# A change to a kernel

A Trainium2 kernel in raw Bass. Each change is traced through the code before it is run; then its result is given, and at the end why.

## The inputs

From the reference program:

~~~python
kernel_name = 'mk_xattn_seq_d4_seqx_r8_c907c8'
~~~

The reference program's inputs, by name, type and shape:

~~~text
x: float32 [1, 1024, 128]
ctx_1024: float32 [1, 6404, 128]
itok_BxS2_4_31999: int32 [1, 6404]
ctxb_2048x64: float32 [1, 6404, 64]
mask_BxS_ff1: float32 [1, 1024]
mask_BxS2_ik0: int32 [1, 6404]
L0_xattn_Wq: float32 [128, 128]
L0_xattn_bq: float32 [128]
L0_xattn_Wk: float32 [128, 128]
L0_xattn_bk: float32 [128]
L0_xattn_Wv: float32 [128, 128]
L0_xattn_bv: float32 [128]
L0_xattn_Wg: float32 [256, 128]
L0_xattn_bg: float32 [128]
L1_xattn_ln1_g: float32 [128]
L1_xattn_ln1_b: float32 [128]
L1_xattn_ln2_g: float32 [128]
L1_xattn_ln2_b: float32 [128]
L1_xattn_ln3_g: float32 [128]
L1_xattn_ln3_b: float32 [128]
L1_xattn_Wq_s: float32 [128, 128]
L1_xattn_Wk_s: float32 [128, 128]
L1_xattn_Wv_s: float32 [128, 128]
L1_xattn_proj_s_w: float32 [128, 128]
L1_xattn_proj_s_b: float32 [128]
L1_xattn_Wq_c: float32 [128, 128]
L1_xattn_Wk_c: float32 [128, 128]
L1_xattn_Wv_c: float32 [128, 128]
L1_xattn_proj_c_w: float32 [128, 128]
L1_xattn_proj_c_b: float32 [128]
L1_xattn_w1: float32 [128, 512]
L1_xattn_b1: float32 [512]
L1_xattn_w2: float32 [512, 128]
L1_xattn_b2: float32 [128]
L2_xattn_Wq: float32 [128, 1024]
L2_xattn_bq: float32 [1024]
L2_xattn_Wk: float32 [128, 1024]
L2_xattn_bk: float32 [1024]
L2_xattn_Wv: float32 [128, 1024]
L2_xattn_bv: float32 [1024]
L2_xattn_Wo: float32 [1024, 128]
L2_xattn_bo: float32 [128]
L2_xattn_gamma: float32 [128]
L2_xattn_beta: float32 [128]
L3_xattn_A: float32 [64, 64]
L3_xattn_Bmat: float32 [128, 64]
L3_xattn_Cmat: float32 [64, 128]
L3_xattn_W_in: float32 [128, 128]
L3_xattn_b_in: float32 [128]
L3_xattn_W_qkv: float32 [384, 128]
L3_xattn_b_qkv: float32 [384]
L3_xattn_W_o: float32 [128, 128]
L3_xattn_b_o: float32 [128]
L3_xattn_W_prog: float32 [128, 64]
L3_xattn_b_prog: float32 [128]
L3_xattn_g1: float32 [128]
L3_xattn_beta1: float32 [128]
L3_xattn_g2: float32 [128]
L3_xattn_beta2: float32 [128]
~~~

## The kernel

This version passes the check below. Parts that the changes do not touch are left out, as marked.

~~~python
from contextlib import ExitStack
import concourse.bass as bass
from concourse import mybir
F32 = mybir.dt.float32
F32R = mybir.dt.float32r
I32 = mybir.dt.int32
ACT = mybir.ActivationFunctionType
ALU = mybir.AluOpType
AX = mybir.AxisListType
P = 128
D = 128
NQ = 1024
QT = NQ // P
HALF = NQ // 2
NK = 6404
KT = -(-NK // P)
KPAD = KT * P
FULL = NK // P
TAIL = NK - FULL * P
CHUNK = 512
# ... lines 21 to 25 left out
class Machine:
    def __init__(self, nc, ctx):
        self.nc, self.ctx, self.counts = nc, ctx, {}
        self.scores = [self.psum(f"scores{i}", [P, NQ]) for i in range(2)]
        self.work = [self.psum(f"work{i}", [P, CHUNK]) for i in range(2)]
# ... lines 31 to 37 left out
    def sb(self, name, shape, dt=F32, ctx=None):
        return (ctx or self.ctx).enter_context(self.nc.sbuf_tensor(name, shape, dt))
    def psum(self, name, shape):
        return self.ctx.enter_context(self.nc.psum_tensor(name, shape, F32))
    def sem(self, name):
        return self.ctx.enter_context(self.nc.semaphore(name))
    def shared(self, name, total):
        if name not in self.counts:
            self.counts[name] = [self.sem(name), 0]
        sem, before = self.counts[name]
        self.counts[name][1] += total
        return sem, before
def constants(m):
    nc = m.nc
    made = m.sem("constants_made")
    with nc.Block() as block:
        @block.gpsimd
        def _(pool):
            nc.gpsimd.memset(m.ident[:, :], 0.0).then_inc(made, 1)
            nc.gpsimd.memset(m.neg_ident[:, :], 0.0).then_inc(made, 1)
            nc.gpsimd.memset(m.ones[:, :], 1.0).then_inc(made, 1)
            pool.wait_ge(made, 3)
            for tile, value in ((m.ident, 1.0), (m.neg_ident, -1.0)):
                nc.gpsimd.affine_select(out=tile[:, :], in_=tile[:, :], compare_op=ALU.not_equal, fill=value,
                                        base=0, pattern=[[-1, P]], channel_multiplier=1).then_inc(made, 1)
            pool.wait_ge(made, 5)
def load_rows(m, tag, dram, rows, n, queue):
    full = n // P
    total = 16 * (len(chunks(full, 13)) + (n > full * P))
    loaded, count = m.shared("rows_loaded", total)
# ... lines 68 to 75 left out
def turn(m, tag, rows, out_t, n, gain=None, shift=None, dram=None):
# ... lines 77 to 81 left out
    with nc.Block() as block:
        @block.sync
        def _(sp):
            if dram is not None:
                loaded, count = load_rows(m, tag, dram, rows, n, sp)
                sp.wait_ge(loaded, count)
            sp.nop().then_inc(landed, 1)
        @block.tensor
        def _(pe):
            pe.wait_ge(landed, l0 + 1)
            for i, (a, w) in enumerate(parts):
                if i >= 2:
                    pe.wait_ge(copied, c0 + i - 1)
                for b, r in chunks(w, P):
                    last = nc.tensor.transpose(m.work[i % 2][:, b:b + r], rows[0:r, (a + b) // P, :],
                                               m.ident[0:r, 0:r])
                last.then_inc(turned, 1)
        @block.vector
        def _(dve):
            for i, (a, w) in enumerate(parts):
                dve.wait_ge(turned, t0 + i + 1)
                if gain is None:
                    nc.vector.tensor_copy(out_t[:, a:a + w], m.work[i % 2][:, 0:w]).then_inc(copied, 1)
                else:
                    nc.vector.tensor_scalar(out_t[:, a:a + w], m.work[i % 2][:, 0:w], gain, shift,
                                            ALU.mult, ALU.add).then_inc(copied, 1)
            dve.wait_ge(copied, c0 + len(parts))
# ... lines 109 to 113 left out
    (got, g0), (rooted, r0) = m.shared("stats", 2 + 2 * tiles), m.shared("stats_rooted", 1)
    (inverted, i0), (scaled, s0) = m.shared("stats_inverted", 1), m.shared("rows_scaled", tiles)
# ... lines 116 to 139 left out
            def _(act):
                act.wait_ge(got, g0 + 2 + 2 * tiles)
                nc.scalar.activation(root[:, :], mean_var[:, :, 1], ACT.Sqrt, bias=eps[:, :]).then_inc(rooted, 1)
                act.wait_ge(rooted, r0 + 1)
def load_columns(m, tag, pairs):
    nc = m.nc
    loaded, before = m.shared("small_loaded", 16 * len(pairs))
    with nc.Block() as block:
        @block.sync
        def _(sp):
            for dst, src in pairs:
                sp.dma_start(dst, src, allow_slow_non_contiguous=True).then_inc(loaded, 16)
            sp.wait_ge(loaded, before + 16 * len(pairs))
def column(v):
    return v.rearrange("(p a) -> p a", a=1)
def row(v):
    return v.rearrange("(a n) -> a n", a=1)
def gated_attention(m, w, scratch_ctx):
    nc = m.nc
    scale = float(D) ** -0.5
    with ExitStack() as ctx:
        sb = lambda name, shape, dt=F32: m.sb(name, shape, dt, ctx)
        wq, wk, wv = (sb(f"g_w{n}", [D, D]) for n in "qkv")
        wg = sb("g_wg", [D, 2, D])
        bq, bk = sb("g_bq", [D, 1]), sb("g_bk", [D, 1])
# ... lines 165 to 181 left out
        k_parts, q_parts = chunks(NK), chunks(NQ)
# ... lines 183 to 185 left out
        cleared, filled, rounded, freed, done = (m.sem(f"g_{s}") for s in
                                                 ("cleared", "filled", "rounded", "freed", "max_done"))
        with nc.Block() as block:
            @block.gpsimd
            def _(pool):
                nc.gpsimd.memset(k_a[:, NK:KPAD].bitcast(F32), 0.0).then_inc(cleared, 1)
                nc.gpsimd.memset(k_b[:, NK:KPAD].bitcast(F32), 0.0).then_inc(cleared, 1)
                nc.gpsimd.memset(first_row[:, :].bitcast(F32), 0.0).then_inc(cleared, 1)
                nc.gpsimd.memset(max_row[:, :].bitcast(F32), 0.0).then_inc(cleared, 1)
                pool.wait_ge(cleared, 4)
                nc.gpsimd.memset(first_row[0:1, :].bitcast(F32), 1.0).then_inc(cleared, 1)
                pool.wait_ge(cleared, 5)
# ... lines 198 to 234 left out
            def _(act):
                for i, (a, n) in enumerate(k_parts + q_parts):
                    act.wait_ge(filled, i + 1)
                    dst, bias = (k_a, bk) if i < nk else (q_a, bq)
                    nc.scalar.activation(dst[:, a:a + n], m.work[i % 2][:, 0:n], ACT.Identity,
                                         bias=bias[:, :]).then_inc(rounded, 1)
            @block.vector
            def _(dve):
                for i, (a, n) in enumerate(k_parts + q_parts):
                    dve.wait_ge(rounded, i + 1)
                    hi, lo, bias = (k_a, k_b, bk) if i < nk else (q_a, q_b, bq)
# ... lines 246 to 248 left out
                    nc.vector.scalar_tensor_tensor(out=lo[:, a:a + n], in0=m.work[i % 2][:, 0:n],
                                                   scalar=bias[:, :], in1=hi[:, a:a + n].bitcast(F32),
                                                   op0=ALU.add, op1=ALU.subtract).then_inc(freed, 1)
                u = nk + nq
                for t0, n in v_parts:
                    dve.wait_ge(filled, u + 1)
                    whole = min(n, FULL - t0)
# ... lines 256 to 262 left out
                    last.then_inc(freed, 1)
                    u += 1
                for j in range(QT):
                    for c, (a, n) in enumerate(k_parts):
                        dve.wait_ge(filled, u + 1)
                        nc.vector.reduce_max(part_max[:, j, c:c + 1], m.work[u % 2][:, 0:n], AX.X).then_inc(freed, 1)
                        u += 1
                    dve.wait_ge(freed, u)
                    nc.vector.reduce_max(query_max[:, j:j + 1], part_max[:, j, :], AX.X).then_inc(done, 1)
                dve.wait_ge(cleared, 5)
                for h, (a, n) in enumerate(q_parts):
                    dve.wait_ge(filled, u + 1)
                    nc.vector.tensor_copy(max_row[0:1, a:a + n], m.work[u % 2][0:1, 0:n]).then_inc(freed, 1)
                    u += 1
                dve.wait_ge(freed, u)
        scored, exped, added, out_copied = (m.sem(f"g_{s}") for s in ("scored", "exped", "added", "out_copied"))
        att_t, den = q_full, sb("g_den", [P, CHUNK])
        att_t = sb("g_att_t", [D, NQ])
        with nc.Block() as block:
            @block.tensor
            def _(pe):
# ... lines 284 to 295 left out
                def add(t):
# ... lines 297 to 305 left out
                    last.then_inc(added, 1)
# ... lines 307 to 312 left out
            def _(act):
                for t in range(KT):
                    act.wait_ge(scored, t + 1)
                    if t >= 3:
                        act.wait_ge(added, t - 2)
                    r = P if t < FULL else TAIL
                    nc.scalar.activation(probs[t % 3][0:r, :], m.scores[t % 2][0:r, :], ACT.Exp,
                                         scale=scale).then_inc(exped, 1)
            @block.vector
            def _(dve):
                dve.wait_ge(added, KT)
                for h in range(2):
                    nc.vector.tensor_copy(att_t[:, h * HALF:(h + 1) * HALF], m.sums[h][:, :]).then_inc(out_copied, 1)
                nc.vector.tensor_copy(den[0:64, :], m.work[0][0:64, :]).then_inc(out_copied, 1)
                dve.wait_ge(out_copied, 3)
        made, taken, link, gate_read, gate_exped = (m.sem(f"g_{s}") for s in
# ... lines 329 to 335 left out
        with nc.Block() as block:
            @block.tensor
            def _(pe):
# ... lines 339 to 341 left out
                for j in range(QT):
# ... lines 343 to 350 left out
                    nc.tensor.matmul(m.sums[j % 2][:, 0:D], q_full[:, q], wg[:, 0, :], start=True,
                                     stop=True).then_inc(made, 1)
            @block.vector
            def _(dve):
# ... lines 355 to 363 left out
                for j in range(QT):
                    dve.wait_ge(made, j + 1)
# ... lines 366 to 372 left out
                    nc.vector.tensor_tensor(gate[:, j, :], m.sums[j % 2][:, 0:D], gate[:, j, :],
                                            ALU.add).then_inc(taken, 1)
# ... lines 375 to 385 left out
            def _(act):
                act.wait_ge(gate_read, 1)
                nc.scalar.activation(gate[:, :, :], gate[:, :, :], ACT.Exp, scale=-1.0).then_inc(gate_exped, 1)
                act.wait_ge(gate_exped, 1)
class Heads:
    def __init__(self, tag, heads, d, keys, scale, causal=False, masked=False):
        self.tag, self.heads, self.d, self.keys, self.scale = tag, heads, d, keys, scale
        self.causal, self.masked = causal, masked
        self.wide = d == 64
        self.blocks = [0, 64] if self.wide else [0, 32, 64]
        self.max_at = 64 if self.wide else 96
        self.tiles = -(-keys // P)
        self.k_parts, self.q_parts = chunks(keys), chunks(NQ)
        self.v_parts = chunks(self.tiles, CHUNK // d if self.wide else 32)
        self.max_parts = [(j, c, a, n) for j in range(QT)
# ... lines 401 to 409 stand in the diff
        prep += [("row", i, a, n) for i, (a, n) in enumerate(self.q_parts)]
        self.prep_units = prep
    def rows(self, t):
        return min(P, self.keys - t * P)
    def first_query(self, t):
        return P * t if self.causal and t >= 2 else 0
    def last_chunk(self, j, c):
        return c == max(cc for jj, cc, _, _ in self.max_parts if jj == j)
def all_values(m, tag, dram, wv, key_t, v_all, keys):
# ... lines 419 to 421 left out
    made, taken, loaded = (m.sem(f"{tag}_v_{n}") for n in ("made", "taken", "loaded"))
    with nc.Block() as block:
        @block.sync
        def _(sp):
            sp.dma_start(wv[:, :], dram).then_inc(loaded, 16)
        @block.tensor
        def _(pe):
            pe.wait_ge(loaded, 16)
            for i, (a, n) in enumerate(parts):
                if i >= 2:
                    pe.wait_ge(taken, i)
                for t in range(a, a + n):
                    r = min(P, keys - t * P)
                    last = nc.tensor.matmul(m.work[i % 2][0:r, (t - a) * width:(t - a + 1) * width],
                                            key_t[:, t * P:t * P + r], wv[:, :], start=True, stop=True)
                last.then_inc(made, 1)
        @block.vector
        def _(dve):
            nc.vector.memset(v_all[:, tiles - 1, :], 0.0).then_inc(taken, 1)
            dve.wait_ge(taken, 1)
            for i, (a, n) in enumerate(parts):
                dve.wait_ge(made, i + 1)
                whole = min(n, keys // P - a)
                if whole:
                    last = nc.vector.tensor_copy(v_all[:, a:a + whole, :],
                                                 m.work[i % 2][:, 0:whole * width].rearrange("p (t w) -> p t w", w=width))
                if whole < n:
                    r = keys - (a + whole) * P
                    last = nc.vector.tensor_copy(v_all[0:r, a + whole, :],
# ... lines 451 to 459 stand in the diff
        k_s = [sb(f"k{i}", [P, keys_w], F32R) for i in range(2)]
        q_s = [sb(f"q{i}", [P, NQ], F32R) for i in range(2)]
        if s.wide:
            k2_s = [sb(f"k2{i}", [P, keys_w], F32R) for i in range(2)]
            q2_s = [sb(f"q2{i}", [P, NQ], F32R) for i in range(2)]
            qm_s = [sb(f"qm{i}", [P, NQ], F32R) for i in range(2)]
            passes = [(k_s, q_s), (k2_s, q2_s)]
            max_q, max_k, row_q = qm_s, k2_s, q2_s
            den_s = sb("den", [P, CHUNK])
            mask_int, mask_bias = sb("mask_int", [P, NT], I32), sb("mask_bias", [P, NT])
        else:
            passes = [(k_s, q_s)]
            max_q, max_k, row_q = q_s, k_s, q_s
# ... lines 473 to 484 stand in the diff
        query_max = sb("query_max", [P, QT])
        inv = sb("inv", [P, QT])
        sem = lambda name: m.sem(f"{tag}_{name}")
        cleared, mask_in, mask_done = sem("cleared"), sem("mask_in"), sem("mask_done")
        mask_zero, keys_in = sem("mask_zero"), sem("keys_in")
        staged, out_staged = ([sem(f"{n}staged{i}") for i in range(2)] for n in ("", "out_"))
        filled, rounded, freed = (sem(n) for n in ("filled", "rounded", "freed"))
        tile_max, max_done, inverted = sem("tile_max"), sem("max_done"), sem("inverted")
        scored, exped, added, acc_taken = (sem(n) for n in ("scored", "exped", "added", "acc_taken"))
        with nc.Block() as block:
            @block.gpsimd
            def _(pool):
                n = 0
                def put(value, ap):
                    nonlocal n
                    nc.gpsimd.memset(ap, value).then_inc(cleared, 1)
                    n += 1
                    pool.wait_ge(cleared, n)
                whole = s.keys // P
# ... lines 504 to 515 stand in the diff
                            put(1.0, wo_s[i][at:at + 1, D:D + 1])
                        put(1.0, k2_s[i][64:65, :].bitcast(F32))
                        put(1.0, qm_s[i][96:97, :].bitcast(F32))
# ... lines 519 to 533 stand in the diff
                    sp.wait_ge(mask_in, 16 * 8)
        if s.masked:
            with nc.Block() as block:
                @block.sync
                def _(sp):
                    whole = s.keys // P
                    sp.dma_start(mask_int[:, 0:whole], masks[0, 0:whole * P].rearrange("(t p) -> p t", p=P),
                                 allow_slow_non_contiguous=True).then_inc(keys_in, 16)
                    sp.dma_start(mask_int[0:s.rows(whole), whole:NT], column(masks[0, whole * P:s.keys]),
                                 allow_slow_non_contiguous=True).then_inc(keys_in, 16)
# ... lines 544 to 549 left out
                def _(dve):
                    for i, (a, n) in enumerate(chunks(s.keys, NQ)):
                        dve.wait_ge(mask_in, 16 * (i + 1))
                        for b in range(2):
                            last = nc.vector.tensor_scalar(k2_s[b][96:97, a:a + n], probs[i % 2][96:97, 0:n].bitcast(I32),
                                                           0.0, MASKED, ALU.is_equal, ALU.mult)
                        last.then_inc(mask_done, 1)
                    dve.wait_ge(keys_in, 32)
                    nc.vector.tensor_scalar(mask_bias[:, :], mask_int[:, :], 0.0, NEVER, ALU.is_equal,
                                            ALU.mult).then_inc(mask_done, 1)
# ... lines 560 to 568 stand in the diff
        U = len(s.out_units) + len(s.prep_units)
        UP = len(s.prep_units)
        first_out = len(s.out_units)
        def unit_base(h):
            return UP if isinstance(h, int) and h == 0 else 2 * UP + (h - 1) * U
        def step_units(h_is_first, has_next):
            units = ([] if h_is_first else s.out_units) + (s.prep_units if has_next is not None else [])
            slots = [[] for _ in range(NT)]
            for u, unit in enumerate(units):
# ... lines 578 to 584 left out
            with engine.Fori(0, (H - 2) // 2) as i:
                step(2 * i + 1, 1, False, i + 2)
                step(2 * i + 2, 0, False, i + 2)
            step(H - 1, 1, False, None)
            finish()
        with nc.Block() as block:
            @block.sync
# ... lines 592 to 605 stand in the diff
                                     w["Wo"][bass.ds(h * d, d), :]).then_inc(out_staged[par], 16)
                stage(0, 0)
# ... lines 608 to 618 stand in the diff
                with sp.Fori(0, (H - 4) // 2) as i:
                    step(2 * i + 1, 1, True)
                    step(2 * i + 2, 0, True)
                step(H - 3, 1, True)
                step(H - 2, 0, False)
                for par in range(2):
                    sp.wait_ge(staged[par], 16 * stage_dmas * (H // 2))
                    sp.wait_ge(out_staged[par], 16 * out_dmas * (H // 2))
            @block.tensor
            def _(pe):
                def fill(unit, base, u, par, h, nth=0):
                    kind, i, a, n = unit
                    bank = work[u % NW]
                    if u >= NW:
                        pe.wait_ge(freed, base + u - NW + 1)
                    if kind == "out":
                        if i == 0:
                            pe.wait_ge(out_staged[par], 16 * out_dmas * nth)
# ... lines 637 to 649 left out
                    elif kind == "k":
                        if i == 0:
                            pe.wait_ge(staged[par], 16 * stage_dmas * nth)
                        last = nc.tensor.matmul(bank[:, 0:n], wk_s[par][:, :], key_t[:, a:a + n], start=True, stop=True)
                    elif kind == "q":
                        last = nc.tensor.matmul(bank[:, 0:n], wq_s[par][:, :], query_t[:, a:a + n], start=True, stop=True)
                    elif kind == "v":
                        for t in range(a, a + n):
                            r = s.rows(t)
                            last = nc.tensor.matmul(bank[0:r, (t - a) * d:(t - a + 1) * d], key_t[:, t * P:t * P + r],
                                                    wv_s[par][:, :], start=True, stop=True)
# ... lines 661 to 667 stand in the diff
                        if edge:
                            last = nc.tensor.matmul(bank[:, n - P:n], m.ident[:, :], masks["later_key"][:, :],
                                                    start=False, stop=True)
                    else:
                        if i == 0:
                            pe.wait_ge(max_done, QT * (h + 1))
                        for c in range(4):
# ... lines 675 to 678 left out
                def score(h, par, t, half):
                    prev = prev_user(t, 2)
                    first = half == (1 if s.first_query(t) >= HALF else 0)
                    if first and not (isinstance(h, int) and h == 0 and prev < 0):
                        pe.wait_ge(exped, h * NT + prev + 1)
# ... lines 684 to 699 left out
                def add(h, par, t, part):
                    if part == 0:
                        pe.wait_ge(exped, h * NT + t + 1)
                        if t == 0 and not (isinstance(h, int) and h == 0):
                            pe.wait_ge(acc_taken, h)
                    if part < 2:
# ... lines 706 to 716 left out
                        else:
                            at = 64 * half + 32 * (t % 2)
                            last = nc.tensor.matmul(m.sums[0][at:at + 32, o], v_s[par][:, t, :], p,
                                                    start=(t < 2), stop=ends)
                    else:
                        for half in range(2):
                            at = 64 * half + 32 * (t % 2)
# ... lines 724 to 726 left out
                    if part == (2 if s.wide else 1):
                        last.then_inc(added, 1)
# ... lines 729 to 731 left out
                def step(h, par, is_first, has_next):
                    base = unit_base(h)
                    slots = step_units(is_first, has_next)
                    pe.wait_ge(freed, base)
# ... lines 736 to 746 left out
                def finish():
                    base = unit_base(H - 1) + first_out
# ... lines 749 to 751 left out
            @block.scalar
            def _(act):
                def split_count(h):
                    return s.n_split * h
                def take(unit, base, u, par, h):
                    kind, i, a, n = unit
                    if kind not in "kq":
# ... lines 759 to 768 stand in the diff
                    for u, unit in enumerate(s.prep_units):
                        take(unit, 0, u, 0, 0)
                def step(h, par, is_first, has_next):
                    base = unit_base(h)
                    slots = step_units(is_first, has_next)
                    for t in range(NT):
                        act.wait_ge(scored, h * NT + t + 1)
                        prev = prev_user(t, s.n_probs)
                        if not (isinstance(h, int) and h == 0 and prev < 0):
                            act.wait_ge(added, h * NT + prev + 1)
                        q0 = s.first_query(t)
                        nc.scalar.activation(probs[t % s.n_probs][:, q0:NQ], m.scores[t % 2][:, q0:NQ], ACT.Exp,
                                             bias=mask_bias[:, t:t + 1] if s.masked else 0.0,
# ... lines 782 to 784 left out
                    act.wait_ge(added, (h + 1) * NT)
                    if not is_first:
                        act.wait_ge(freed, base + first_out)
                    if s.wide:
                        nc.scalar.activation(den_s[:, :], m.sums[1][:, :], ACT.Copy)
                    nc.scalar.activation(acc_s[:, :], m.sums[0][:, :], ACT.Copy).then_inc(acc_taken, 1)
                run(act, prepare, step, lambda: None)
            @block.vector
            def _(dve):
                def take(unit, base, u, par, h):
                    kind, i, a, n = unit
                    bank = work[u % NW]
                    if kind in "kq":
# ... lines 798 to 812 stand in the diff
                        if whole:
                            last = nc.vector.tensor_copy(v_s[par][:, a:a + whole, 0:d],
                                                         bank[:, 0:whole * d].rearrange("p (t d) -> p t d", d=d))
                        if whole < n:
                            r = s.rows(a + whole)
                            last = nc.vector.tensor_copy(v_s[par][0:r, a + whole, 0:d],
                                                         bank[0:r, whole * d:(whole + 1) * d])
# ... lines 820 to 825 stand in the diff
                        last = nc.vector.tensor_copy(row_q[par][s.max_at:s.max_at + 1, a:a + n],
                                                     bank[s.max_at:s.max_at + 1, 0:n])
                    else:
                        dve.wait_ge(filled, base + u + 1)
                        g, j0 = len(a), a[0]
                        out = bank[:, 0:g * (D + 1)].rearrange("p (g n) -> p g n", n=D + 1)
                        nc.vector.reciprocal(inv[:, j0:j0 + g], out[:, :, D]).then_inc(inverted, 1)
# ... lines 833 to 837 left out
                    last.then_inc(freed, 1)
                    if kind == "max" and s.last_chunk(j, c):
                        dve.wait_ge(freed, base + u + 1)
# ... lines 841 to 844 left out
                def step(h, par, is_first, has_next):
                    base = unit_base(h)
# ... lines 847 to 852 left out
                def finish():
                    base = unit_base(H - 1) + first_out
                    for u, unit in enumerate(s.out_units):
                        take(unit, base, u, 1, H - 1)
                    dve.wait_ge(freed, base + first_out)
                run(dve, prepare, step, finish)
def add_row(m, tag, pieces, plain):
    nc = m.nc
    (spread, s0), (made, m0) = m.shared("row_spread", len(pieces) + 1), m.shared("row_made", 1)
    added, a0 = m.shared("row_added", QT)
    with ExitStack() as ctx:
        cols = m.sb(f"{tag}_cols", [P, max(1, len(pieces)), P], ctx=ctx)
        with nc.Block() as block:
            @block.tensor
            def _(pe):
                pe.wait_ge(spread, s0 + len(pieces) + 1)
                for i, (v, w) in enumerate(pieces):
                    nc.tensor.matmul(m.work[0][:, 0:D], cols[0:v.shape[0], i, :], w, start=(i == 0), stop=False)
                nc.tensor.matmul(m.work[0][:, 0:D], m.ones[0:1, :], plain, start=(not pieces),
                                 stop=True).then_inc(made, 1)
            @block.vector
            def _(dve):
# ... lines 875 to 878 left out
                dve.wait_ge(made, m0 + 1)
                for j in range(QT):
                    nc.vector.tensor_tensor(m.x[:, j, :], m.work[0][:, 0:D], m.x[:, j, :],
                                            ALU.add).then_inc(added, 1)
                dve.wait_ge(added, a0 + QT)
def feed_forward(m, w):
    nc = m.nc
    HID = 4
    with ExitStack() as ctx:
        sb = lambda name, shape, dt=F32: m.sb(name, shape, dt, ctx)
# ... lines 889 to 895 left out
        with nc.Block() as block:
# ... lines 897 to 914 left out
            def _(act):
                for n in range(2 * HID):
                    c, h = divmod(n, 2)
                    act.wait_ge(up, n + 1)
                    nc.scalar.activation(hid[:, c, h * HALF:(h + 1) * HALF], m.work[n % 2][:, :], ACT.Gelu,
                                         bias=b1[:, c:c + 1]).then_inc(gelu, 1)
            @block.vector
            def _(dve):
                for j in range(QT):
                    dve.wait_ge(down, j + 1)
                    nc.vector.tensor_tensor(m.x[:, j, :], m.sums[j % 2][:, 0:D], m.x[:, j, :],
                                            ALU.add).then_inc(taken, 1)
                    dve.wait_ge(taken, 2 * j + 1)
                    nc.vector.tensor_tensor(m.x[:, j, :], m.x[:, j, :], b2[:, :], ALU.add).then_inc(taken, 1)
                dve.wait_ge(taken, 2 * QT)
def copy_x(m, tag, dst):
    nc = m.nc
    done = m.sem(f"{tag}_done")
    with nc.Block() as block:
        @block.vector
        def _(dve):
            nc.vector.tensor_copy(dst[:, :, :], m.x[:, :, :]).then_inc(done, 1)
            dve.wait_ge(done, 1)
def normalized_queries(m, tag, gain, shift):
    with ExitStack() as ctx:
        rows = m.sb(f"{tag}_rows", [P, QT, D], ctx=ctx)
        cols = m.sb(f"{tag}_gs", [D, 2], ctx=ctx)
# ... lines 942 to 944 left out
def scan_layer(m, w, out):
# ... lines 946 to 948 left out
    with ExitStack() as ctx:
        sb = lambda name, shape, dt=F32: m.sb(name, shape, dt, ctx)
# ... lines 951 to 960 left out
        made, taken = m.sem("s_made"), m.sem("s_taken")
        with nc.Block() as block:
            @block.tensor
            def _(pe):
                nc.tensor.transpose(m.work[0][:, 0:D], w_in[:, :], m.ident[:, :]).then_inc(made, 1)
                nc.tensor.transpose(m.work[1][0:S, 0:S], a_nat[:, :], m.ident[0:S, 0:S]).then_inc(made, 1)
                pe.wait_ge(taken, 4)
                for h in range(2):
                    nc.tensor.matmul(m.work[h][:, :], w_in_t[:, :], m.x_t[:, h * HALF:(h + 1) * HALF], start=True,
                                     stop=True).then_inc(made, 1)
                for h in range(2):
                    pe.wait_ge(taken, 5 + h)
                    nc.tensor.matmul(m.sums[h][0:S, :], bmat[:, :], y_t[:, h * HALF:(h + 1) * HALF], start=True,
                                     stop=True).then_inc(made, 1)
                for h in range(2):
                    pe.wait_ge(taken, 7 + h)
                    nc.tensor.matmul(m.work[h][0:S, :], a_t[0:S, :], u_t[:, h * HALF:(h + 1) * HALF], start=True,
                                     stop=True).then_inc(made, 1)
# ... lines 979 to 1000 left out
        with nc.Block() as block:
            @block.tensor
            def _(pe):
                with pe.Fori(0, NQ // BLK) as b:
                    pe.wait_ge(u_ready, b + 1)
                    for i in range(BLK):
                        z = m.work[i % 2][0:S, 0:1]
                        if i >= 1:
                            pe.wait_ge(silu_done, b * BLK + i)
                        nc.tensor.matmul(z, a_t[:, :], h_blk[:, i:i + 1], start=True, stop=True).then_inc(summed, 1)
            @block.scalar
            def _(act):
                with act.Fori(0, NQ // BLK) as b:
                    act.wait_ge(u_ready, b + 1)
                    for i in range(BLK):
                        act.wait_ge(summed, b * BLK + i + 1)
                        nc.scalar.activation(h_blk[0:S, i + 1:i + 2], m.work[i % 2][0:S, 0:1], ACT.Silu,
                                             bias=au_blk[:, i:i + 1]).then_inc(silu_done, 1)
            @block.vector
            def _(dve):
                with dve.Fori(0, NQ // BLK) as b:
                    nc.vector.tensor_copy(au_blk[:, :], au_t[:, bass.ds(b * BLK, BLK)]).then_inc(u_ready, 1)
                    dve.wait_ge(silu_done, (b + 1) * BLK)
                    nc.vector.tensor_copy(h_t[:, bass.ds(b * BLK, BLK + 1)], h_blk[0:S, :]).then_inc(h_saved, 1)
                    dve.wait_ge(h_saved, 2 * b + 1)
                    nc.vector.tensor_copy(h_blk[0:S, 0:1], h_blk[0:S, BLK:BLK + 1]).then_inc(h_saved, 1)
                    dve.wait_ge(h_saved, 2 * b + 2)
        summed_s, put, added, stored = (m.sem(f"s_{n}") for n in ("states", "put", "added", "stored"))
        with nc.Block() as block:
            @block.vector
            def _(dve):
                nc.vector.tensor_tensor(h_t[:, 0:NQ], h_t[:, 0:NQ], u_t[:, :], ALU.add).then_inc(summed_s, 1)
                for j in range(QT):
                    dve.wait_ge(put, j + 1)
                    nc.vector.tensor_tensor(m.x[:, j, :], m.work[j % 2][:, 0:D], m.x[:, j, :],
                                            ALU.add).then_inc(added, 1)
            @block.tensor
            def _(pe):
                pe.wait_ge(summed_s, 1)
                for j in range(QT):
                    if j >= 2:
                        pe.wait_ge(added, j - 1)
                    nc.tensor.matmul(m.work[j % 2][:, 0:D], h_t[:, j * P:(j + 1) * P], cmat[:, :], start=True,
                                     stop=True).then_inc(put, 1)
            @block.sync
            def _(sp):
                sp.wait_ge(added, QT)
                sp.dma_start(out.rearrange("(t p) d -> p t d", p=P), m.x[:, :, :]).then_inc(stored, 16)
                sp.wait_ge(stored, 16)
def program(nc, A, out):
    with ExitStack() as ctx:
# ... lines 1052 to 1114 left out
                def _(dve):
                    for j in range(QT):
                        nc.vector.tensor_tensor(m.x[:, j, :], m.x[:, j, :], gb[:, 0, :], ALU.mult).then_inc(scaled, 1)
                    dve.wait_ge(scaled, QT)
                    for j in range(QT):
                        nc.vector.tensor_tensor(m.x[:, j, :], m.x[:, j, :], gb[:, 1, :], ALU.add).then_inc(scaled, 1)
                    dve.wait_ge(scaled, 2 * QT)
        w3 = L[3]
        with ExitStack() as c:
            rows = m.sb("ctx_rows3", [P, KT, D], ctx=c)
            gs = m.sb("gs3", [D, 2], ctx=c)
            loaded = m.sem("ctx3_in")
            with nc.Block() as block:
                @block.sync
                def _(sp):
                    done, count = load_rows(m, "ctx3", ctx_in, rows, NK, sp)
                    sp.dma_start(gs[:, 0:1], column(w3["g1"])).then_inc(loaded, 16)
                    sp.dma_start(gs[:, 1:2], column(w3["beta1"])).then_inc(loaded, 16)
                    sp.wait_ge(done, count)
                    sp.wait_ge(loaded, 32)
# ... lines 1135 to 1148 left out
        head_attention(m, Heads("last", 8, 16, NK, 0.25),
                       dict(Wq=w_t[:, 0:D], Wk=w_t[:, D:2 * D], Wv=w_t[:, 2 * D:3 * D], Wo=w_t[:, 3 * D:4 * D],
                            bq=w3["b_qkv"][0:D], bk=w3["b_qkv"][D:2 * D]), m.ctx_t, m.x_t)
        normalized_queries(m, "ln5", w3["g2"], w3["beta2"])
        with ExitStack() as c:
# ... lines 1154 to 1159 left out
            made, copied = m.sem("prog_made"), m.sem("prog_copied")
            with nc.Block() as block:
                @block.tensor
                def _(pe):
                    for t in range(KT):
                        r = P if t < FULL else TAIL
                        last = nc.tensor.matmul(m.work[0][0:64, 0:1], prog[0:r, t, :], m.ones[0:r, 0:1],
                                                start=(t == 0), stop=(t == KT - 1))
                    last.then_inc(made, 1)
                    nc.tensor.transpose(m.work[1][0:64, 0:D], w_prog[:, :], m.ident[:, :]).then_inc(made, 1)
                @block.vector
                def _(dve):
                    dve.wait_ge(made, 2)
                    nc.vector.tensor_scalar(mean[:, :], m.work[0][0:64, 0:1], 1.0 / NK, None, ALU.mult).then_inc(copied, 1)
                    nc.vector.tensor_copy(w_prog_t[:, :], m.work[1][0:64, 0:D]).then_inc(copied, 1)
                    dve.wait_ge(copied, 2)
# ... lines 1176 to 1195 left out
~~~

## The check

Each version is built for the chip and then run in the instruction-level simulator with its race detector on. The run must end, and the outputs must be finite and agree with the reference within bounds. A version can fail by a data race, a semaphore race, a deadlock, NaN or inf, wrong values, a read of memory that it has not written, or a refusal by the build. The simulator fills memory that was never written with NaN and refuses most reads of bytes that still belong to an earlier tile.

## Change 1, to the kernel above

~~~diff
--- before.py
+++ after.py
@@ -401,9 +401,10 @@
                           for c, (a, n) in enumerate(chunks((j + 1) * P if causal else keys))]
         self.n_probs = 2 if self.wide else 3
         self.out_units = [("out", c, list(range(a, a + n)), None) for c, (a, n) in enumerate(chunks(QT, 2))]
-        prep = [("k", i, a, n) for i, (a, n) in enumerate(self.k_parts)]
-        prep += [("q", i, a, n) for i, (a, n) in enumerate(self.q_parts)]
+        prep = []
         if self.wide:
+            prep += [("k", i, a, n) for i, (a, n) in enumerate(self.k_parts)]
+            prep += [("q", i, a, n) for i, (a, n) in enumerate(self.q_parts)]
             prep += [("v", i, a, n) for i, (a, n) in enumerate(self.v_parts)]
         self.n_split = len(self.k_parts) + len(self.q_parts)
         prep += [("max", j, c, (a, n)) for j, c, a, n in self.max_parts]
@@ -451,9 +452,77 @@
                                                  m.work[i % 2][0:r, whole * width:(whole + 1) * width])
                 last.then_inc(taken, 1)
             dve.wait_ge(taken, len(parts) + 1)
+def split_projections(m, s, w, key_t, query_t):
+    nc, tag = m.nc, s.tag
+    k_dram = nc.dram_tensor(f"{tag}_k_parts", [2, P, s.keys], F32R, kind="Internal").ap()
+    q_dram = nc.dram_tensor(f"{tag}_q_parts", [2, P + 1, NQ], F32R, kind="Internal").ap()
+    jobs = [(0, a, n) for a, n in s.k_parts] + [(1, a, n) for a, n in s.q_parts]
+    biased = w["bq"] is not None
+    loads = 4 if biased else 2
+    RING = 4
+    with ExitStack() as ctx:
+        hi = [m.sb(f"{tag}_hi{i}", [P, CHUNK], F32R, ctx) for i in range(RING)]
+        lo = [m.sb(f"{tag}_lo{i}", [P, CHUNK], F32R, ctx) for i in range(RING)]
+        weights = [m.sb(f"{tag}_w{n}_all", [D, P], ctx=ctx) for n in "kq"]
+        bias = [m.sb(f"{tag}_b{n}_all", [P, 1], ctx=ctx) for n in "kq"]
+        zeros = m.sb(f"{tag}_zeros", [1, NQ], F32R, ctx)
+        loaded, i0 = m.shared("split_loaded", 16 * loads)
+        cleared, z0 = m.shared("split_cleared", 3)
+        made, m0 = m.shared("split_made", len(jobs))
+        rounded, r0 = m.shared("split_rounded", len(jobs))
+        parted, p0 = m.shared("split_parted", len(jobs))
+        stored, s0 = m.shared("split_stored", 32 * len(jobs) + 16)
+        with nc.Block() as block:
+            @block.sync
+            def _(sp):
+                sp.wait_ge(cleared, z0 + 3)
+                sp.dma_start(weights[0][:, :], w["Wk"]).then_inc(loaded, 16)
+                sp.dma_start(weights[1][:, :], w["Wq"]).then_inc(loaded, 16)
+                if biased:
+                    sp.dma_start(bias[0][:, :], column(w["bk"])).then_inc(loaded, 16)
+                    sp.dma_start(bias[1][:, :], column(w["bq"])).then_inc(loaded, 16)
+                sp.dma_start(q_dram[0, P:P + 1, :], zeros[:, :]).then_inc(stored, 16)
+                for u, (which, a, n) in enumerate(jobs):
+                    dst = (k_dram, q_dram)[which]
+                    sp.wait_ge(parted, p0 + u + 1)
+                    sp.dma_start(dst[0, 0:P, a:a + n], hi[u % RING][:, 0:n]).then_inc(stored, 16)
+                    sp.dma_start(dst[1, 0:P, a:a + n], lo[u % RING][:, 0:n]).then_inc(stored, 16)
+                sp.wait_ge(stored, s0 + 32 * len(jobs) + 16)
+            @block.gpsimd
+            def _(pool):
+                nc.gpsimd.memset(bias[0][:, :], 0.0).then_inc(cleared, 1)
+                nc.gpsimd.memset(bias[1][:, :], 0.0).then_inc(cleared, 1)
+                nc.gpsimd.memset(zeros[:, :].bitcast(F32), 0.0).then_inc(cleared, 1)
+            @block.tensor
+            def _(pe):
+                pe.wait_ge(loaded, i0 + 16 * loads)
+                for u, (which, a, n) in enumerate(jobs):
+                    if u >= 2:
+                        pe.wait_ge(parted, p0 + u - 1)
+                    nc.tensor.matmul(m.work[u % 2][:, 0:n], weights[which][:, :],
+                                     (key_t, query_t)[which][:, a:a + n], start=True, stop=True).then_inc(made, 1)
+            @block.scalar
+            def _(act):
+                act.wait_ge(loaded, i0 + 16 * loads)
+                for u, (which, a, n) in enumerate(jobs):
+                    act.wait_ge(made, m0 + u + 1)
+                    if u >= RING:
+                        act.wait_ge(stored, s0 + 32 * (u - RING + 1) + 16)
+                    nc.scalar.activation(hi[u % RING][:, 0:n], m.work[u % 2][:, 0:n], ACT.Identity,
+                                         bias=bias[which][:, :]).then_inc(rounded, 1)
+            @block.vector
+            def _(dve):
+                for u, (which, a, n) in enumerate(jobs):
+                    dve.wait_ge(rounded, r0 + u + 1)
+                    nc.vector.scalar_tensor_tensor(out=lo[u % RING][:, 0:n], in0=m.work[u % 2][:, 0:n],
+                                                   scalar=bias[which][:, :], in1=hi[u % RING][:, 0:n].bitcast(F32),
+                                                   op0=ALU.add, op1=ALU.subtract).then_inc(parted, 1)
+    return k_dram, q_dram
 def head_attention(m, s, w, key_t, query_t, masks=None):
     nc, tag, d = m.nc, s.tag, s.d
     H, NT = s.heads, s.tiles
+    if not s.wide:
+        k_dram, q_dram = split_projections(m, s, w, key_t, query_t)
     with ExitStack() as ctx:
         sb = lambda name, shape, dt=F32: m.sb(f"{tag}_{name}", shape, dt, ctx)
         keys_w = NT * P
@@ -473,12 +542,12 @@
         v_w = 64 if s.wide else 32
         v_s = [sb(f"v{i}", [P, NT, v_w]) for i in range(2)]
         probs = [sb(f"probs{i}", [P, NQ]) for i in range(s.n_probs)]
-        wk_s, wq_s = ([sb(f"{n}{i}", [D, P]) for i in range(2)] for n in ("wk", "wq"))
         if s.wide:
+            wk_s, wq_s = ([sb(f"{n}{i}", [D, P]) for i in range(2)] for n in ("wk", "wq"))
+            bk_s, bq_s = ([sb(f"{n}{i}", [P, 1]) for i in range(2)] for n in ("bk", "bq"))
             wv_s = [sb(f"wv{i}", [D, d]) for i in range(2)]
         else:
             v_all, wv = sb("v_all", [P, NT, H * d]), sb("wv", [D, H * d])
-        bk_s, bq_s = ([sb(f"{n}{i}", [P, 1]) for i in range(2)] for n in ("bk", "bq"))
         wo_s = [sb(f"wo{i}", [P, D + 1]) for i in range(2)]
         acc_s = sb("acc", [P, CHUNK])
         part_max = sb("part_max", [P, QT, 13])
@@ -504,12 +573,12 @@
                 if s.masked:
                     nc.gpsimd.memset(mask_int[:, :], 0).then_inc(mask_zero, 1)
                 for i in range(2):
-                    for t in (wk_s[i], wq_s[i], bk_s[i], bq_s[i], wo_s[i]):
+                    for t in (wo_s[i],) + ((wk_s[i], wq_s[i], bk_s[i], bq_s[i]) if s.wide else ()):
                         put(0.0, t[:, :])
                 for i in range(2):
-                    if whole < NT:
-                        put(0.0, k_s[i][:, s.keys:keys_w].bitcast(F32))
                     if s.wide:
+                        if whole < NT:
+                            put(0.0, k_s[i][:, s.keys:keys_w].bitcast(F32))
                         for t in (k2_s[i], q2_s[i], qm_s[i]):
                             put(0.0, t[:, :].bitcast(F32))
                         for at in (0, 32, 64, 96):
@@ -519,15 +588,23 @@
                         if whole < NT:
                             put(0.0, v_s[i][:, whole, :])
                     else:
-                        put(1.0, bk_s[i][96:97, :])
+                        put(0.0, q_s[i][:, :].bitcast(F32))
                         put(0.0, v_s[i][:, :, :])
                         put(1.0, v_s[i][:, 0:whole, d:d + 1])
                         if whole < NT:
                             put(1.0, v_s[i][0:s.rows(whole), whole, d:d + 1])
             if not s.wide:
+                @block.vector
+                def _(dve):
+                    for i in range(2):
+                        nc.vector.memset(k_s[i][:, :].bitcast(F32), 0.0).then_inc(keys_in, 1)
+                    for i in range(2):
+                        dve.wait_ge(keys_in, i + 1)
+                        nc.vector.memset(k_s[i][96:97, 0:s.keys].bitcast(F32), 1.0).then_inc(keys_in, 1)
+                    dve.wait_ge(keys_in, 4)
                 @block.sync
                 def _(sp):
-                    sp.wait_ge(cleared, 10)
+                    sp.wait_ge(cleared, 2)
                     for i in range(2):
                         for at in (0, 32, 64, 96):
                             sp.dma_start(wo_s[i][at + d:at + d + 1, D:D + 1], m.ones[0:1, 0:1]).then_inc(mask_in, 16)
@@ -560,9 +637,10 @@
                     dve.wait_ge(mask_done, i + 2)
         if not s.wide:
             all_values(m, tag, w["Wv"], wv, key_t, v_all, s.keys)
-        stage_dmas = 2 * len(s.blocks) + (1 if s.wide else 0)
+        stacked = list(zip(s.blocks, (0, 0, 1), (0, 1, 0)))
+        stage_dmas = 2 * len(s.blocks) + 1
         out_dmas = 2 if s.wide else 4
-        if w["bq"] is not None:
+        if s.wide:
             stage_dmas += 2 * len(s.blocks)
         work = m.work if s.wide else m.work + [m.sums[1]]
         NW = len(work)
@@ -592,14 +670,18 @@
             def _(sp):
                 def stage(h, par):
                     cols = bass.ds(h * d, d)
+                    if not s.wide:
+                        for at, k_part, q_part in stacked:
+                            sp.dma_start(k_s[par][at:at + d, 0:s.keys], k_dram[k_part, cols, :]).then_inc(staged[par], 16)
+                            sp.dma_start(q_s[par][at:at + d, :], q_dram[q_part, cols, :]).then_inc(staged[par], 16)
+                        sp.dma_start(q_s[par][s.max_at:s.max_at + 1, :], q_dram[0, P:P + 1, :]).then_inc(staged[par], 16)
+                        return
                     for at in s.blocks:
                         sp.dma_start(wk_s[par][:, at:at + d], w["Wk"][:, cols]).then_inc(staged[par], 16)
                         sp.dma_start(wq_s[par][:, at:at + d], w["Wq"][:, cols]).then_inc(staged[par], 16)
-                        if w["bq"] is not None:
-                            sp.dma_start(bk_s[par][at:at + d, :], column(w["bk"])[cols, :]).then_inc(staged[par], 16)
-                            sp.dma_start(bq_s[par][at:at + d, :], column(w["bq"])[cols, :]).then_inc(staged[par], 16)
-                    if s.wide:
-                        sp.dma_start(wv_s[par][:, :], w["Wv"][:, cols]).then_inc(staged[par], 16)
+                        sp.dma_start(bk_s[par][at:at + d, :], column(w["bk"])[cols, :]).then_inc(staged[par], 16)
+                        sp.dma_start(bq_s[par][at:at + d, :], column(w["bq"])[cols, :]).then_inc(staged[par], 16)
+                    sp.dma_start(wv_s[par][:, :], w["Wv"][:, cols]).then_inc(staged[par], 16)
                 def stage_out(h, par):
                     for at in ((0, 64) if s.wide else (0, 32, 64, 96)):
                         sp.dma_start(wo_s[par][at:at + d, 0:D],
@@ -608,11 +690,15 @@
                 stage(1, 1)
                 stage_out(0, 0)
                 stage_out(1, 1)
-                sp.wait_ge(freed, UP)
-                stage(2, 0)
+                if s.wide:
+                    sp.wait_ge(freed, UP)
+                    stage(2, 0)
                 def step(h, par, more):
-                    sp.wait_ge(freed, unit_base(h))
-                    if more:
+                    if not s.wide:
+                        sp.wait_ge(added, h * NT)
+                        stage(h + 1, 1 - par)
+                    elif more:
+                        sp.wait_ge(freed, unit_base(h))
                         stage(h + 2, par)
                     sp.wait_ge(freed, unit_base(h) + first_out)
                     stage_out(h + 1, 1 - par)
@@ -661,7 +747,10 @@
                     elif kind == "max":
                         j, c, (a, n) = i, a, n
                         if j == 0 and c == 0:
-                            pe.wait_ge(freed, base + u)
+                            if s.wide:
+                                pe.wait_ge(freed, base + u)
+                            else:
+                                pe.wait_ge(staged[par], 16 * stage_dmas * nth)
                         edge = s.causal and s.last_chunk(j, c)
                         last = nc.tensor.matmul(bank[:, 0:n], max_q[par][:, j * P:(j + 1) * P],
                                                 max_k[par][:, a:a + n], start=True, stop=not edge)
@@ -759,10 +848,9 @@
                         return
                     act.wait_ge(filled, base + u + 1)
                     dst, bias = (k_s, bk_s) if kind == "k" else (q_s, bq_s)
-                    if s.wide:
-                        again = k2_s if kind == "k" else qm_s
-                        nc.scalar.activation(again[par][0:64, a:a + n], work[u % NW][0:64, 0:n], ACT.Identity,
-                                             bias=bias[par][0:64, :])
+                    again = k2_s if kind == "k" else qm_s
+                    nc.scalar.activation(again[par][0:64, a:a + n], work[u % NW][0:64, 0:n], ACT.Identity,
+                                         bias=bias[par][0:64, :])
                     nc.scalar.activation(dst[par][:, a:a + n], work[u % NW][:, 0:n], ACT.Identity,
                                          bias=bias[par][:, :]).then_inc(rounded, 1)
                 def prepare():
@@ -798,15 +886,10 @@
                         dve.wait_ge(rounded, s.n_split * h + i + 1 + (len(s.k_parts) if kind == "q" else 0))
                         bias = bk_s if kind == "k" else bq_s
                         hi = (k_s if kind == "k" else q_s)[par]
-                        if s.wide and kind == "q":
-                            lo, r = q2_s[par], slice(0, 64)
-                        else:
-                            lo, r = hi, slice(64, 128 if s.wide else 96) if kind == "k" else slice(32, 64)
+                        lo, r = (hi, slice(64, 128)) if kind == "k" else (q2_s[par], slice(0, 64))
                         last = nc.vector.scalar_tensor_tensor(out=lo[r, a:a + n], in0=bank[r, 0:n], scalar=bias[par][r, :],
                                                               in1=hi[r, a:a + n].bitcast(F32), op0=ALU.add,
                                                               op1=ALU.subtract)
-                        if not s.wide and kind == "q" and i == len(s.q_parts) - 1:
-                            last = nc.vector.tensor_copy(v_s[par][:, :, 0:d], v_all[:, :, bass.ds(h * d, d)])
                     elif kind == "v":
                         dve.wait_ge(filled, base + u + 1)
                         whole = min(n, s.keys // P - a)
@@ -820,6 +903,8 @@
                     elif kind == "max":
                         j, c, (a, n) = i, a, n
                         dve.wait_ge(filled, base + u + 1)
+                        if not s.wide and j == 0 and c == 0:
+                            nc.vector.tensor_copy(v_s[par][:, :, 0:d], v_all[:, :, bass.ds(h * d, d)])
                         last = nc.vector.reduce_max(part_max[:, j, c:c + 1], bank[:, 0:n], AX.X)
                     elif kind == "row":
                         dve.wait_ge(filled, base + u + 1)
~~~

### Trace

1. The diff in order.
 - `Heads`: non-wide `prep` loses "k" and "q" and keeps "max" and "row".
 - New `split_projections`: DRAM `k_dram`, `q_dram`; rings `hi`, `lo` of 4 slots; `weights`, `bias`, `zeros`; semaphores loaded, cleared, made, rounded, parted, stored; banks `m.work[0..1]`.
 - `wk_s`, `wq_s`, `bk_s`, `bq_s` become wide only.
 - Clears: `q_s` on Pool, `k_s` on Vector through `keys_in`; sync waits `cleared` 2, not 10.
 - `stage_dmas` becomes 7 for non-wide; `stage` copies from DRAM; sync `step` waits on `added` and stages h+1.
 - PE: the first max unit waits on `staged`. ACT and Vector lose their narrow branches; the `v_s` copy moves to the first max unit.

2. Unit counts. Non-wide units are now only max and row. `UP` and `U` are computed from the lists, and every unit still ends in `last.then_inc(freed, 1)`. In prepare, u=0,1,2 use three free banks; from u=3 the `freed` wait applies. Step 0 uses base `UP` behind `pe.wait_ge(freed, base)`. The counts agree.

3. Clears. The first two `put` calls cover `wo_s[0]` and `wo_s[1]`, each followed by its own wait, so sync's `cleared` 2 covers exactly the tiles its DMAs touch. Vector clears `k_s[0]`, `k_s[1]`, waits 1 and 2, and writes row 96 to 1.0 over `s.keys` columns; start partition 96 is legal. `keys_in` is otherwise used only when masked. Rows outside the blocks hold zero, so the 128-row matmul reads no NaN.

4. Zero of the max row. Does the max matmul of a later head meet the previous row at q partition 96? The seventh DMA of `stage` writes `q_dram[0, P:P+1, :]` there, stored from `zeros`. PE waits for all 7, 16*7*nth, before the first max. Row 128 of `q_dram[1]` is never written and never read.

5. Staging order. For `last` H=8: initially heads 0 and 1, then steps 1..6 stage 2..7. At step 1 sync waits `added` 51, so head 0's scores and adds are finished before `k_s[0]`, `q_s[0]` change. At step 6 it waits 306 and stages head 7. Each parity receives 4 stages, 28 DMAs, 448 increments, and the final wait asks 16*7*4 = 448. PE can reach the adds of head h-1 without head h+1, so no cycle appears. Each parity has one batch in flight, since PE took the earlier batch's full count first.

6. `v_s` copy. At head h+1 it writes the slot used by head h-1. The max fill follows `staged`, which follows `added` h*NT. Its own readers come after row units whose `freed` increments are later on the same Vector queue. This closes.

7. `split_projections`, start. Sync waits `cleared` z0+3 before loading over the zeroed `bias`; PE and ACT wait for the full 16*loads. Without a bias, `bias` holds zeros, ordered through sync. The operands are [D,128] by [D,n] with n at most 512, one bank.

8. PSUM there. Job 2 writes `work[0]` after `parted` p0+1, which is job 0's Vector read; job 14 waits p0+13, job 12. ACT reads before Vector through `rounded`. No bank is shared at one time.

9. Ring reuse. `chunks(6404)` gives 13 jobs and the queries 2, hence 15. Sync for each job waits only `parted`, then issues two stores, each with `.then_inc(stored, 16)`; it never waits for a store to finish before the last line. ACT has:
 `if u >= RING: act.wait_ge(stored, s0 + 32 * (u - RING + 1) + 16)`.
 At u=4 this asks s0+48, intended as the zero row plus job 0's `hi` and `lo`. By then jobs 1, 2 and 3 may be issued as well: one plus eight DMAs in flight, up to 144 increments on the same semaphore.

10. Does anything make those 48 belong to the first three DMAs? The Trainium skill (DMA: Bandwidth & Descriptors) states that completion is not FIFO per issuing engine, and that two DMAs in flight on one semaphore can satisfy a wait for the earlier one with the later one's engine completions. The issuing queue is the same, which that page says is no substitute for order. The zero-row store is one row while `hi` stores span 128 partitions, so their engine shares differ too.

11. Consequence by hand. Zero row 16, job 0 `hi` and `lo` 15 each and 2 from job 1 `hi` gives 48 while one engine is still reading job 0 `hi`. ACT then writes `hi[0]` for job 4, and Vector writes `lo[0]` after it. At u=9, a middle trip, the wait is s0+208, while jobs up to 8 can have contributed 304. At u=14 it is s0+368, with up to 464 possible. Does backpressure narrow this to one outstanding job? PE runs two ahead of Vector through `parted`, and nothing ties job 1 to job 0's store. The wait can be met by different increments. By contrast `staged[par]` waits take whole batches.

12. End of the function: sync waits s0+496 = 32*15+16, the full total, so reads of `k_dram` and `q_dram` by later staging are ordered. `hi`, `lo` are released after that.

13. Weighing. Steps 2 to 8 and 12 close. The fault is the partial wait on `stored`, present on every call from u=4, which the detector should meet before any later phase. It is an ambiguous semaphore wait first, and through it an unordered overwrite of `hi`. A detector that treated one queue's completions as ordered would let it through, but the Trainium skill gives no such order. The forecast is a semaphore race.

Verdict before the run: it fails with a semaphore race (chance of passing: 17 in 100).

### Result

The version was refused by the build.

~~~text
ValueError: only gpsimd can initiate dmas that cast (dtypes that differ, or float32r to float32r), but attempted to cast in_=AP(tensor=SBTensorHandle(name='self_zeros', shape=VecI64([1, 1024]), dtype=dt.float32r, base_partition=0, manual_sbuf_range=None, manual_base_name=None, donated_from=None), offset=0, ap=[[1024, 1], [1, 1024]], const_val=None, runtime_checks=(), dep_tracking_offset=None) to out=AP(tensor=DRamTensorHandle(name='self_q_parts', shape=VecI64([2, 129, 1024]), dtype=dt.float32r, base_partition=0, manual_sbuf_range=None, manual_base_name=None, donated_from=None), offset=131072, ap=[[1024, 1], [1, 1024]], const_val=None, runtime_checks=(), dep_tracking_offset=None)
  line 1169, in program: head_attention(m, Heads("self", 16, 8, NQ, float(D) ** -0.5, causal=True),
  line 525, in head_attention: k_dram, q_dram = split_projections(m, s, w, key_t, query_t)
  line 476, in split_projections: @block.sync
  line 484, in _: sp.dma_start(q_dram[0, P:P + 1, :], zeros[:, :]).then_inc(stored, 16)
~~~

## Trying a fix

The build stops at line 484, the store of `zeros` into `q_dram[0, P:P + 1, :]`. Both sides are float32r, and the message counts float32r to float32r as a cast, which only gpsimd may initiate. The change set this off by declaring `zeros`, `k_dram` and `q_dram` as F32R and moving them on sync. The two `hi`/`lo` stores and the three `k_s`/`q_s` loads in `stage` repeat the slip. The bits are already rounded, so a repair needs a plain copy: F32 DRAM tensors and F32 views of every SBUF side, leaving the matmul dtypes alone. Steps 9 to 11 of the trace name a further fault, the partial wait on `stored`. Sync now awaits each job's full count before issuing the next, so later increments follow the counted ones.

~~~diff
--- before.py
+++ after.py
@@ -455,6 +455,6 @@
 def split_projections(m, s, w, key_t, query_t):
     nc, tag = m.nc, s.tag
-    k_dram = nc.dram_tensor(f"{tag}_k_parts", [2, P, s.keys], F32R, kind="Internal").ap()
-    q_dram = nc.dram_tensor(f"{tag}_q_parts", [2, P + 1, NQ], F32R, kind="Internal").ap()
+    k_dram = nc.dram_tensor(f"{tag}_k_parts", [2, P, s.keys], F32, kind="Internal").ap()
+    q_dram = nc.dram_tensor(f"{tag}_q_parts", [2, P + 1, NQ], F32, kind="Internal").ap()
     jobs = [(0, a, n) for a, n in s.k_parts] + [(1, a, n) for a, n in s.q_parts]
     biased = w["bq"] is not None
@@ -482,11 +482,11 @@
                     sp.dma_start(bias[0][:, :], column(w["bk"])).then_inc(loaded, 16)
                     sp.dma_start(bias[1][:, :], column(w["bq"])).then_inc(loaded, 16)
-                sp.dma_start(q_dram[0, P:P + 1, :], zeros[:, :]).then_inc(stored, 16)
+                sp.dma_start(q_dram[0, P:P + 1, :], zeros[:, :].bitcast(F32)).then_inc(stored, 16)
                 for u, (which, a, n) in enumerate(jobs):
                     dst = (k_dram, q_dram)[which]
                     sp.wait_ge(parted, p0 + u + 1)
-                    sp.dma_start(dst[0, 0:P, a:a + n], hi[u % RING][:, 0:n]).then_inc(stored, 16)
-                    sp.dma_start(dst[1, 0:P, a:a + n], lo[u % RING][:, 0:n]).then_inc(stored, 16)
-                sp.wait_ge(stored, s0 + 32 * len(jobs) + 16)
+                    sp.dma_start(dst[0, 0:P, a:a + n], hi[u % RING][:, 0:n].bitcast(F32)).then_inc(stored, 16)
+                    sp.dma_start(dst[1, 0:P, a:a + n], lo[u % RING][:, 0:n].bitcast(F32)).then_inc(stored, 16)
+                    sp.wait_ge(stored, s0 + 32 * (u + 1) + 16)
             @block.gpsimd
             def _(pool):
@@ -673,7 +673,10 @@
                     if not s.wide:
                         for at, k_part, q_part in stacked:
-                            sp.dma_start(k_s[par][at:at + d, 0:s.keys], k_dram[k_part, cols, :]).then_inc(staged[par], 16)
-                            sp.dma_start(q_s[par][at:at + d, :], q_dram[q_part, cols, :]).then_inc(staged[par], 16)
-                        sp.dma_start(q_s[par][s.max_at:s.max_at + 1, :], q_dram[0, P:P + 1, :]).then_inc(staged[par], 16)
+                            sp.dma_start(k_s[par][at:at + d, 0:s.keys].bitcast(F32),
+                                         k_dram[k_part, cols, :]).then_inc(staged[par], 16)
+                            sp.dma_start(q_s[par][at:at + d, :].bitcast(F32),
+                                         q_dram[q_part, cols, :]).then_inc(staged[par], 16)
+                        sp.dma_start(q_s[par][s.max_at:s.max_at + 1, :].bitcast(F32),
+                                     q_dram[0, P:P + 1, :]).then_inc(staged[par], 16)
                         return
                     for at in s.blocks:
~~~

All six float32r DMAs become float32 copies of unchanged bits. In `split_projections` sync holds at s0+48, s0+80 and so on, so only one job's stores are in flight and the wait of ACT at u=4 is unambiguous; the last trip still asks the full total. No semaphore or tile is added. The remaining risks are a rule on how float32r matmul operands must be produced, and a fault in the left-out `nth` arguments or in the new staging order. Chance of passing: 70 in 100.

The patched version passed the check.

The pass confirms that the build accepts all six DMA lines with `F32` views and that the outputs agree; the patched version was not run on a chip. It cures the refusal. No run had the `stored` wait without its repair, so that hunk is not proven by itself. That hunk gives up the overlap of one job's stores with the next job's; one semaphore per ring slot would keep it.

## Why change 1 failed

The Trainium skill (DMA: Bandwidth & Descriptors) ties a cast to DMAs issued from GpSimd, and says that a float32r source is read as float32, so a float32r destination always casts. Before the change the staging DMAs from `sync` filled `F32` tiles, and `activation` and `scalar_tensor_tensor` wrote `k_s` and `q_s`. The `F32` views lose no rounding, since the engines had already written `hi` and `lo` through `F32R` outputs.

On a chip. The build refuses this version, so no program exists and nothing reaches a chip.

The trace in hindsight. Step 4 quoted `q_dram[0, P:P+1, :]` and the store from `zeros`, and asked only who writes the row. Step 9 asked of the `hi` and `lo` stores only how they count. Neither set the dtypes against the issuing engine, although `F32R` stands in the declarations and the block is `@block.sync`.

The counts of steps 9 and 11 recount correctly (144, 208, 304, 368, 464). By the rule for a wait for at least a count, the increments of job 1's stores are ordered neither after the wait of `u=4` nor after the increments it counts, so the partial wait on `stored` is a second likely fault; no run showed it.

Step 13 ranked that fault first without checking whether the build would accept the DMAs. It was also wrong to call it present on every call: the "self" call has `NQ` keys, so 2 + 2 = 4 jobs, and with `RING = 4` the wait under `u >= RING` is never reached there. The 15 jobs of step 9 belong to the "cross" and "last" calls with their 6404 keys. Step 2 says that the non-wide units are only max and row; that holds for `prep_units`, while `out_units` stays and is counted in `U`, so its conclusion on the counts stands.

To carry over. When a change starts moving `F32R` tiles or DRAM tensors by DMA, compare the dtypes of both operands with the issuing queue: a float32r destination counts as a cast even from a float32r source, and only gpsimd may issue it.
